# A change to a kernel

A Trainium2 kernel in Tile for eight cores. Each change is traced through the code before it is run; then its result is given, and at the end why.

## The inputs

From the reference program:

~~~python
kernel_name = 'mk_prb_d2_jaxref_r4_730af6'
~~~

The reference program's inputs, by name, type and shape, before any split over the cores:

~~~text
L0_attn_x: bfloat16 [1, 4096, 256]
L0_attn_W_q: bfloat16 [256, 256]
L0_attn_W_k: bfloat16 [256, 256]
L0_attn_W_v: bfloat16 [256, 256]
L0_attn_W_g: bfloat16 [256, 256]
L0_attn_W_o: bfloat16 [256, 256]
L0_attn_log_decay: bfloat16 [256]
L0_ffn_expert_sel: bfloat16 [16, 256]
L0_ffn_keys: bfloat16 [16, 256, 128]
L0_ffn_values: bfloat16 [16, 128, 256]
L1_attn_Wg: bfloat16 [4, 256, 256]
L1_attn_bg: bfloat16 [4, 256]
L1_attn_Wv: bfloat16 [4, 256, 256]
L1_attn_bv: bfloat16 [4, 256]
L1_attn_Wd: bfloat16 [4, 256, 256]
L1_attn_bd: bfloat16 [4, 256]
L1_attn_gate_W: bfloat16 [256, 4]
L1_ffn_gate_w: bfloat16 [8, 256]
L1_ffn_gate_b: bfloat16 [8]
L1_ffn_expert_bias: bfloat16 [8]
L1_ffn_w1: bfloat16 [8, 256, 1024]
L1_ffn_b1: bfloat16 [8, 1024]
L1_ffn_w2: bfloat16 [8, 1024, 256]
L1_ffn_b2: bfloat16 [8, 256]
~~~

## The kernel

This version passes the check below.

~~~python
from contextlib import ExitStack
import concourse.bass as bass
import concourse.tile as tile
from concourse import mybir
from concourse.libnrt import PhysicalAddress
from concourse.replica_groups import get_dma_mask_from_physical, logical_to_physical_core_id
BF = mybir.dt.bfloat16
F32 = mybir.dt.float32
F16 = mybir.dt.float16
I32 = mybir.dt.int32
A = mybir.AluOpType
ACT = mybir.ActivationFunctionType
AX = mybir.AxisListType
NT = 4
NB = 15
NS = NB * 64
PAIRS = [(0, 1), (2, 3), (4, 8), (5, 9), (6, 10), (7, 11), (12, 13), (14,)]
PAIR_LO = [(0, 3, 128, 0), (3, 3, 64, 320), (6, 2, 128, 768)]
PAIR_HI = [(0, 2, 128, 0), (2, 4, 64, 448), (6, 2, 128, 768)]
GROUPS = [list(range(8))]
def input_shard_spec():
    return {"L0_attn_x": (None, ("core_a", "core_b", "hbm"), None)}
def kernel(tc, ins, outs):
    nc = tc.nc
    ins = {k: v[:] for k, v in ins.items()}
    out = outs[0]
    x_in = ins["L0_attn_x"]
    pid = nc.vector.partition_id()
    with ExitStack() as st:
        cp = st.enter_context(tc.sbuf_pool(name="const", bufs=1))
        wp = st.enter_context(tc.sbuf_pool(name="work", bufs=1))
        sp = st.enter_context(tc.sbuf_pool(name="stream", bufs=3))
        zp = st.enter_context(tc.sbuf_pool(name="zs", bufs=4))
        dp = st.enter_context(tc.tile_pool(name="dram", bufs=1, space=bass.MemoryType.DRAM))
        pm = st.enter_context(tc.psum_pool(name="pm", bufs=4))
        pa = st.enter_context(tc.psum_pool(name="pa", bufs=1))
        ps = st.enter_context(tc.psum_pool(name="ps", bufs=2))
        def sb(shape, dt, name, pool=wp, tag=None):
            return pool.tile(shape, dt, name=name, tag=tag or name)
        def mm(o, l, r, start, stop):
            return nc.tensor.matmul(o, l, r, start=start, stop=stop, skip_group_check=True)
        def after(later, earlier):
            tc.add_manual_dep(later.ins, earlier.ins.name, mybir.DependencyInfo(mybir.DependencyClass.NoSync, mybir.DependencyReason.DATA), reason="queue order")
        x = sb([128, NT, 256], BF, "x")
        xr = x_in[0].rearrange("(j p) d -> p j d", p=128)
        nc.sync.dma_start(out=x[:, 0:2], in_=xr[:, 0:2])
        nc.scalar.dma_start(out=x[:, 2:4], in_=xr[:, 2:4])
        W5 = sb([128, 5, 2, 256], BF, "W5", cp)
        w5 = {}
        for i, n in enumerate(("q", "k", "g", "v", "o")):
            src = ins["L0_attn_W_" + n]
            w5[n] = W5[:, i]
            nc.sync.dma_start(out=w5[n], in_=src.rearrange("(o p) d -> p o d", p=128) if n == "o" else src.rearrange("(p o) d -> p o d", o=2))
        sm24 = sb([24, 256], BF, "sm24", cp)
        nc.scalar.dma_start(out=sm24[0:16, :], in_=ins["L0_ffn_expert_sel"])
        nc.scalar.dma_start(out=sm24[16:24, :], in_=ins["L1_ffn_gate_w"])
        ld = sb([128, 1], BF, "ld", cp)
        nc.scalar.dma_start(out=ld[:], in_=ins["L0_attn_log_decay"][0:1].partition_broadcast(128))
        keys = sb([128, 16, 2, 128], BF, "keys", tag="T4a")
        for q in range(2):
            nc.sync.dma_start(out=keys[:, q * 8:(q + 1) * 8], in_=ins["L0_ffn_keys"][q * 8:(q + 1) * 8].rearrange("e (p k) h -> p e k h", k=2))
        vals = sb([128, 16, 256], BF, "vals", tag="T4b")
        nc.sync.dma_start(out=vals[:], in_=ins["L0_ffn_values"].rearrange("e h v -> h e v"))
        ones = sb([128, 128], BF, "ones", cp)
        nc.vector.memset(ones[:], 1.0)
        mhalf = sb([128, NT], F32, "mhalf", cp)
        nc.vector.memset(mhalf[:], -0.5)
        warm = sb([128, 1], F32, "warm", cp)
        nc.scalar.activation(out=warm[:], in_=mhalf[:, 0:1], func=ACT.Sigmoid)
        pw = ps.tile([128, 4, 128], F32, name="pt")
        for i in range(8):
            mm(pw[:], ones[:], ones[:].unsqueeze(1).broadcast_to([128, 4, 128]), start=True, stop=True)
        ident = sb([128, 128], BF, "ident", cp)
        nc.gpsimd.affine_select(out=ident[:], in_=ones[:], pattern=[[1, 128]], compare_op=A.is_equal, fill=0.0, base=0, channel_multiplier=-1)
        class LN:
            def __init__(self, src, name):
                self.src = src
                self.xn = sb([128, NT, 256], BF, name + "xn")
                self.xT = sb([128, 2, 512], BF, name + "xT")
                self.mv = sb([128, NT, 2], F32, name + "mv")
                self.rs = sb([128, NT], F32, name + "rs")
            def stats(self, js):
                for j in js:
                    st6 = sp.tile([128, 6], F32, name="st6")
                    nc.vector.bn_stats(out=st6[:], in_=self.src[:, j])
                    nc.vector.bn_aggr(out=self.mv[:, j], in_=st6[:])
                s = slice(js[0], js[-1] + 1)
                nc.vector.tensor_scalar(out=self.rs[:, s], in0=self.mv[:, s, 1], scalar1=1e-5, scalar2=None, op0=A.add)
                nc.gpsimd.tensor_tensor(out=self.rs[:, s], in0=self.rs[:, s], in1=mhalf[:, s], op=A.pow)
            def norm(self, js, copy):
                for j in js:
                    nc.vector.tensor_scalar(out=self.xn[:, j], in0=self.src[:, j], scalar1=self.mv[:, j, 0:1], scalar2=self.rs[:, j:j + 1], op0=A.subtract, op1=A.mult)
                n = len(js)
                ptt = ps.tile([128, 2, n, 128], BF, name="pt")
                for i, j in enumerate(js):
                    for k in range(2):
                        nc.tensor.transpose(ptt[:, k, i], self.xn[:, j, k::2], ident[:])
                return copy(out=self.xT[:, :, js[0] * 128:(js[-1] + 1) * 128], in_=ptt[:].rearrange("p k j t -> p k (j t)"))
        smT = sb([128, 2, 24], BF, "smT", cp)
        pt = ps.tile([128, 2, 24], BF, name="pt")
        for k in range(2):
            nc.tensor.transpose(pt[:, k], sm24[:, k::2], ident[0:24, 0:24])
        nc.scalar.copy(out=smT[:], in_=pt[:])
        Msb = sb([128, 2, 256], BF, "Msb", cp)
        pM = pm.tile([128, 2, 256], F32, name="mm")
        for d1 in range(2):
            for o in range(2):
                mm(pM[:, d1], w5["q"][:, o, d1::2], w5["k"][:, o], start=(d1 == 0 and o == 0), stop=(d1 == 1 and o == 1))
        nc.scalar.copy(out=Msb[:], in_=pM[:])
        ln1 = LN(x, "a")
        for js in ((0, 1), (2, 3)):
            ln1.stats(js)
        ln1.norm((0, 1), nc.scalar.copy)
        last_x = ln1.norm((2, 3), nc.vector.tensor_copy)
        xT = ln1.xT
        wT = {}
        for n in ("v", "g", "o"):
            t = sb([128, 2, 256], BF, "wT_" + n, cp)
            pt = ps.tile([128, 2, 256], BF, name="pt")
            for o in range(2):
                for k in range(2):
                    nc.tensor.transpose(pt[:, k, o * 128:(o + 1) * 128], w5[n][:, o, k::2], ident[:])
            (nc.scalar.copy if n == "g" else nc.vector.tensor_copy)(out=t[:], in_=pt[:])
            wT[n] = t
        m01 = sb([128, 128], BF, "m01", cp)
        nc.gpsimd.affine_select(out=m01[:], in_=ones[:], pattern=[[1, 128]], compare_op=A.is_ge, fill=0.0, base=0, channel_multiplier=-1)
        nc.gpsimd.affine_select(out=m01[:], in_=m01[:], pattern=[[-32, 4], [0, 32]], compare_op=A.is_ge, fill=0.0, base=0, channel_multiplier=1)
        dec = sb([128, 1], F32, "dec", cp)
        nc.scalar.activation(out=dec[:], in_=ld[:], func=ACT.Sigmoid)
        dmask = sb([128, 128], F32, "dmask", cp)
        dstep = sb([128, 128], F32, "dstep", cp)
        ds_ = nc.vector.tensor_scalar(out=dstep[:], in0=m01[:], scalar1=dec[:], scalar2=None, op0=A.mult)
        after(ds_, last_x)
        nc.vector.tensor_tensor_scan(out=dmask[:], data0=dstep[:], data1=ident[:], initial=0.0, op0=A.mult, op1=A.add)
        U = sb([128, 128], BF, "U", cp)
        nc.gpsimd.affine_select(out=U[:], in_=ones[:], pattern=[[1, 128]], compare_op=A.is_ge, fill=0.0, base=-1, channel_multiplier=-1)
        def iota(shape, dt, name, pattern, base, cm):
            t = sb(shape, dt, name, cp)
            nc.gpsimd.iota(t[:], pattern=pattern, base=base, channel_multiplier=cm, allow_small_or_imprecise_dtypes=True)
            return t
        iot = iota([128, NS], F16, "iot", [[1, NS]], 0, 0)
        k64 = iota([128, 7], F32, "k64", [[64, 7]], 64, 0)
        e64 = iota([128, 8], F32, "e64", [[64, 8]], 0, 0)
        sidx = sb([128, 8], F32, "sidx", cp)
        sid2 = sb([128, 8], F32, "sid2", cp)
        for t, runs in ((sidx, PAIR_LO), (sid2, PAIR_HI)):
            for lo, n, step, base in runs:
                nc.gpsimd.iota(t[:, lo:lo + n], pattern=[[step, n]], base=base, channel_multiplier=1, allow_small_or_imprecise_dtypes=True)
        nc.gpsimd.tensor_copy(out=sidx[64:128], in_=sid2[64:128])
        bidx = iota([128, 8], F32, "bidx", [[1, 8]], 0, 0)
        rsel = sb([128, 8, 9], BF, "rsel", cp)
        nc.gpsimd.affine_select(out=rsel[:], in_=ones[:, 0:72].rearrange("p (r i) -> p r i", i=9), pattern=[[1, 8], [-1, 9]], compare_op=A.is_equal, fill=0.0, base=0, channel_multiplier=0)
        rev = iota([128, 8], F32, "rev", [[-1, 8]], 8, 0)
        id16 = sb([128, 128], F16, "id16", cp)
        nc.gpsimd.tensor_copy(out=id16[:], in_=ident[:])
        f8 = sb([64, 8], F32, "f8", cp)
        f8_ = nc.vector.tensor_reduce(out=f8[:], in_=ident[0:64, 0:64].rearrange("p (e f) -> p f e", e=8), axis=AX.X, op=A.add)
        e8 = sb([64, 8], F32, "e8", cp)
        e8_ = nc.vector.tensor_reduce(out=e8[:], in_=ident[0:64, 0:64].rearrange("p (e f) -> p e f", e=8), axis=AX.X, op=A.add)
        nc.vector.tensor_tensor(out=e8[:], in0=e8[:], in1=bidx[0:64], op=A.mult)
        after(f8_, ds_)
        after(e8_, f8_)
        mysel = sb([128, 9], BF, "mysel", cp)
        my_ = nc.vector.tensor_copy(out=mysel[:], in_=rsel[:].rearrange("p r i -> p (r i)")[:, bass.ds(pid * 9, 9)])
        after(my_, e8_)
        pdv = sb([64, 1], F32, "pdv", cp)
        nc.vector.tensor_reduce(out=pdv[:], in_=e8[:], axis=AX.X, op=A.add)
        b24 = sb([24, 128], BF, "b24", cp)
        for i, n in enumerate(("bg", "bv", "bd")):
            nc.gpsimd.dma_start(out=b24[i * 8:(i + 1) * 8, :], in_=ins["L1_attn_" + n].rearrange("m (h p) -> (m h) p", p=128))
        b1n = sb([64, 128], BF, "b1n", cp)
        nc.gpsimd.dma_start(out=b1n[:], in_=ins["L1_ffn_b1"].rearrange("e (f p) -> (e f) p", p=128))
        b2 = sb([8, 256], BF, "b2", cp)
        nc.gpsimd.dma_start(out=b2[:], in_=ins["L1_ffn_b2"])
        gW = sb([128, 2, 4], BF, "gW", cp)
        nc.gpsimd.dma_start(out=gW[:], in_=ins["L1_attn_gate_W"].rearrange("(p k) m -> p k m", k=2))
        gb = sb([1, 2, 8], BF, "gb", cp)
        nc.gpsimd.dma_start(out=gb[:, 0], in_=ins["L1_ffn_gate_b"].unsqueeze(0))
        nc.gpsimd.dma_start(out=gb[:, 1], in_=ins["L1_ffn_expert_bias"].unsqueeze(0))
        bT = sb([128, 88], F32, "bT", cp)
        r1 = sb([128, NT, 256], F32, "r1")
        for j in range(NT):
            nc.gpsimd.tensor_scalar(out=r1[:, j], in0=x[:, j], scalar1=ln1.mv[:, j, 0:1], scalar2=ln1.rs[:, j:j + 1], op0=A.subtract, op1=A.mult)
            nc.gpsimd.tensor_tensor(out=r1[:, j], in0=r1[:, j], in1=x[:, j], op=A.add)
        selT = sb([16, 512], BF, "selT")
        p = pm.tile([128, 512], F32, name="mm")
        for k in range(2):
            mm(p[0:16, :], smT[:, k, 0:16], xT[:, k], start=(k == 0), stop=(k == 1))
        nc.scalar.activation(out=selT[:], in_=p[0:16, :], func=ACT.Sigmoid)
        wa = {}
        for n in ("Wg", "Wv", "Wd"):
            wa[n] = sb([128, 4, 2, 256], BF, "a" + n, cp)
        def load_wa(m2, names=("Wg", "Wv", "Wd")):
            return [nc.sync.dma_start(out=wa[n][:, m2 * 2:m2 * 2 + 2], in_=ins["L1_attn_" + n][m2 * 2:m2 * 2 + 2].rearrange("m (p k) e -> p m k e", k=2)) for n in names]
        selb = [sb([128, 8, 512], BF, f"selb{i}", tag=("T10", "S0")[i]) for i in range(2)]
        sel_d = dp.tile([16, 512], BF, name="sel_d")
        load_wa(0, ("Wg",))
        nc.sync.dma_start(out=sel_d[:], in_=selT[:])
        for q in range(4):
            last_sel = nc.sync.dma_start(out=selb[q // 2][:, q % 2 * 4:q % 2 * 4 + 4], in_=sel_d[q * 4:(q + 1) * 4, :].flatten().partition_broadcast(128))
        def after_sel(d):
            after(d, last_sel)
        for d in load_wa(0, ("Wv", "Wd")) + load_wa(1):
            after_sel(d)
        w1 = sb([128, 8, 2, 1024], BF, "w1", cp)
        w2 = sb([128, 8, 8, 256], BF, "w2", cp)
        for e in range(0, 8, 2):
            after_sel(nc.sync.dma_start(out=w1[:, e:e + 2], in_=ins["L1_ffn_w1"][e:e + 2].rearrange("e (p k) f -> p e k f", k=2)))
            after_sel(nc.sync.dma_start(out=w2[:, e:e + 2], in_=ins["L1_ffn_w2"][e:e + 2].rearrange("e (f p) d -> p e f d", p=128)))
        YT = sb([128, 2, 512], BF, "YT")
        gate = sb([128, 2, 512], BF, "gate")
        for o in range(2):
            p = pm.tile([128, 512], F32, name="mm")
            for k in range(2):
                mm(p[:], Msb[:, k, o::2], xT[:, k], start=(k == 0), stop=(k == 1))
            (nc.vector.tensor_copy if o else nc.scalar.copy)(out=YT[:, o], in_=p[:])
        V = sb([128, NT, 256], BF, "V")
        for j2 in range(2):
            p = pm.tile([128, 2, 256], F32, name="mm")
            for j in range(2):
                for k in range(2):
                    jj = j2 * 2 + j
                    mm(p[:, j], xT[:, k, jj * 128:(jj + 1) * 128], wT["v"][:, k], start=(j == 0 and k == 0), stop=(j == 1 and k == 1))
            nc.vector.tensor_copy(out=V[:, j2 * 2:j2 * 2 + 2], in_=p[:])
        for o in range(2):
            p = pm.tile([128, 512], F32, name="mm")
            for k in range(2):
                mm(p[:], wT["g"][:, k, o * 128:(o + 1) * 128], xT[:, k], start=(k == 0), stop=(k == 1))
            nc.scalar.activation(out=gate[:, o], in_=p[:], func=ACT.Sigmoid)
        ST = sb([128, NT, 128], BF, "ST")
        p = pm.tile([128, NT, 128], F32, name="mm")
        for j in range(NT):
            for k in range(2):
                mm(p[:, j], xT[:, k, j * 128:(j + 1) * 128], YT[:, k, j * 128:(j + 1) * 128], start=(j == 0 and k == 0), stop=(j == NT - 1 and k == 1))
        nc.vector.tensor_tensor(out=ST[:], in0=p[:], in1=dmask[:].unsqueeze(1).broadcast_to([128, NT, 128]), op=A.mult)
        gO = sb([128, 2, 512], BF, "gO")
        for o in range(2):
            p = pm.tile([128, NT, 128], F32, name="mm")
            for j in range(NT):
                mm(p[:, j], V[:, j, o * 128:(o + 1) * 128], ST[:, j], start=(j == 0), stop=(j == NT - 1))
            nc.vector.tensor_tensor(out=gO[:, o], in0=p[:].rearrange("p j t -> p (j t)"), in1=gate[:, o], op=A.mult)
        acc = [pa.tile([128, 2, 256], F32, name=f"acc{i}") for i in range(2)]
        scT = sb([128, 16, 512], BF, "scT", tag="T2")
        x1 = sb([128, NT, 256], F32, "x1")
        ln2 = LN(x1, "b")
        xT2 = ln2.xT
        def scores(hf):
            ts = slice(hf * 256, hf * 256 + 256)
            for e2 in range(8):
                p = pm.tile([128, 2, 256], F32, name="mm")
                for i in range(2):
                    for k in range(2):
                        mm(p[:, i], keys[:, e2 * 2 + i, k], xT[:, k, ts], start=(i == 0 and k == 0), stop=(i == 1 and k == 1))
                o = scT[:, e2 * 2:e2 * 2 + 2, ts]
                sl = selb[e2 // 4][:, e2 % 4 * 2:e2 % 4 * 2 + 2, ts]
                if e2 % 2 or (hf == 0 and e2 < 4):
                    nc.scalar.activation(out=o, in_=p[:], func=ACT.Relu)
                    nc.vector.tensor_tensor(out=o, in0=o, in1=sl, op=A.mult)
                else:
                    nc.vector.scalar_tensor_tensor(out=o, in0=p[:], scalar=0.0, in1=sl, op0=A.max, op1=A.mult)
        def val(j):
            for o in range(2):
                mm(acc[j // 2][:, j % 2], gO[:, o, j * 128:(j + 1) * 128], wT["o"][:, o], start=(j % 2 == 0 and o == 0), stop=False)
            for e in range(16):
                last = mm(acc[j // 2][:, j % 2], scT[:, e, j * 128:(j + 1) * 128], vals[:, e], start=False, stop=(e == 15))
            return last
        def resid(j):
            nc.vector.tensor_tensor(out=x1[:, j], in0=acc[j // 2][:, j % 2], in1=r1[:, j], op=A.add)
        def ln2_of(j):
            resid(j)
            ln2.stats((j,))
            ln2.norm((j,), nc.scalar.copy)
        scores(0)
        for j in range(2):
            v_ = val(j)
            if j == 0:
                first_val = v_
            ln2_of(j)
        pt = ps.tile([128, 88], BF, name="pt")
        btr = nc.tensor.transpose(pt[:, 0:24], b24[:], ident[0:24, 0:24])
        after(btr, first_val)
        nc.tensor.transpose(pt[:, 24:88], b1n[:], ident[0:64, 0:64])
        nc.scalar.copy(out=bT[:], in_=pt[:])
        scores(1)
        for j in range(2, 4):
            val(j)
            ln2_of(j)
        xn2 = ln2.xn
        lg = sb([128, NT, 12], F32, "lg")
        p = pa.tile([128, NT, 12], F32, name="plg", tag="acc0")
        for j in range(NT):
            for k in range(2):
                mm(p[:, j, 0:8], xT2[:, k, j * 128:(j + 1) * 128], smT[:, k, 16:24], start=(j == 0 and k == 0), stop=False)
                mm(p[:, j, 8:12], xT2[:, k, j * 128:(j + 1) * 128], gW[:, k], start=False, stop=False)
            for i in range(2):
                mm(p[:, j, 0:8], ones[0:1, :], gb[:, i], start=False, stop=(j == NT - 1 and i == 1))
        nc.vector.tensor_copy(out=lg[:], in_=p[:])
        def top1(v, n, name):
            mx = sb([128, NT], F32, name + "mx")
            c = sb([128, NT, n], F32, name + "c")
            m2 = sb([128, NT], F32, name + "m2")
            hot = sb([128, NT, n], BF if n == 8 else F32, name + "h")
            def b(t):
                return t[:].unsqueeze(2).broadcast_to([128, NT, n])
            nc.vector.tensor_reduce(out=mx[:], in_=v, axis=AX.X, op=A.max)
            nc.vector.tensor_tensor(out=c[:], in0=v, in1=b(mx), op=A.is_equal)
            nc.vector.tensor_tensor(out=c[:], in0=c[:], in1=rev[:, 8 - n:8].unsqueeze(1).broadcast_to([128, NT, n]), op=A.mult)
            nc.vector.tensor_reduce(out=m2[:], in_=c[:], axis=AX.X, op=A.max)
            nc.vector.tensor_tensor(out=hot[:], in0=c[:], in1=b(m2), op=A.is_equal)
            return mx, hot
        _, oh = top1(lg[:, :, 0:8], 8, "oh")
        pr = pa.tile([128, NT + 1, 8], F32, name="prk", tag="acc1")
        seq = []
        for j in range(NT):
            seq += [(j, ones, i) for i in range(j)] + [(j, U, j)]
        seq += [(NT, ones, i) for i in range(NT)]
        for n, (j, l, i) in enumerate(seq):
            mm(pr[:, j], l[:], oh[:, i], start=(n == 0), stop=(n == len(seq) - 1))
        rk = sb([128, NT + 1, 8], F32, "rk")
        nc.vector.tensor_copy(out=rk[:], in_=pr[:])
        ge = sb([128, 8, 7], F32, "ge")
        nc.vector.tensor_tensor(out=ge[:], in0=rk[:, NT].unsqueeze(2).broadcast_to([128, 8, 7]), in1=k64[:].unsqueeze(1).broadcast_to([128, 8, 7]), op=A.is_gt)
        ob = sb([128, 8], F32, "ob")
        nc.vector.tensor_reduce(out=ob[:], in_=ge[:], axis=AX.X, op=A.add)
        oi = sb([128, 8], F32, "oi")
        nc.vector.tensor_tensor_scan(out=oi[:], data0=ob[:], data1=ob[:], initial=0.0, op0=A.add, op1=A.bypass)
        le = sb([64, 7, 8], F32, "le")
        nc.vector.tensor_tensor(out=le[:], in0=oi[0:64].unsqueeze(1).broadcast_to([64, 7, 8]), in1=bidx[0:64, 0:7].unsqueeze(2).broadcast_to([64, 7, 8]), op=A.is_le)
        ef = sb([64, 7], F32, "ef")
        nc.vector.tensor_reduce(out=ef[:], in_=le[:], axis=AX.X, op=A.add)
        eidx = sb([1, 7], I32, "eidx")
        nc.vector.tensor_scalar(out=eidx[:], in0=ef[0:1], scalar1=7.0, scalar2=None, op0=A.min)
        cst = sb([128, 8], F32, "cst")
        nc.vector.tensor_tensor(out=cst[:], in0=oi[:], in1=ob[:], op=A.subtract)
        nc.vector.tensor_scalar(out=cst[:], in0=cst[:], scalar1=64.0, scalar2=448.0, op0=A.mult, op1=A.add)
        nc.vector.tensor_tensor(out=cst[:], in0=cst[:], in1=e64[:], op=A.subtract)
        def b8(t):
            return t[:].unsqueeze(1).broadcast_to([128, NT, 8])
        po = sb([128, NT, 8], F32, "po")
        nc.vector.scalar_tensor_tensor(out=po[:], in0=rk[:, 0:NT], scalar=64.0, in1=b8(cst), op0=A.is_ge, op1=A.mult)
        nc.vector.tensor_tensor(out=po[:], in0=po[:], in1=rk[:, 0:NT], op=A.add)
        nc.vector.tensor_tensor(out=po[:], in0=po[:], in1=b8(e64), op=A.add)
        nc.vector.tensor_tensor(out=po[:], in0=po[:], in1=oh[:], op=A.mult)
        pos = sb([128, NT], F32, "pos")
        nc.vector.tensor_reduce(out=pos[:], in_=po[:], axis=AX.X, op=A.add)
        pos16 = sb([128, NT], F16, "pos16")
        nc.vector.tensor_copy(out=pos16[:], in_=pos[:])
        P = []
        for j in range(NT):
            t = sb([128, NS], BF, f"P{j}", tag=("YT", "gate", "V", "gO")[j])
            last_P = nc.vector.tensor_scalar(out=t[:], in0=iot[:], scalar1=pos[:, j:j + 1], scalar2=None, op0=A.is_equal)
            P.append(t)
        W = [None] * NB
        ovb = sb([128, 7, 8], F32, "ovb")
        for e in range(8):
            W[e] = (w1[:, e], w2[:, e], bT[:, 24 + e * 8:32 + e * 8], e * 64)
        stags = ["T4a", "T4b", "S0"]
        def load_overflow(b):
            rv = nc.sync.value_load(eidx[0:1, b:b + 1], min_val=0, max_val=7)
            if b < 3:
                sg = sb([128, 4096], BF, f"sg{b}", tag=stags[b])
                a1 = sg[:, 0:2048].rearrange("p (k f) -> p k f", k=2)
                a2 = sg[:, 2048:4096].rearrange("p (f d) -> p f d", f=8)
            else:
                a1, a2 = w1[:, b - 3], w2[:, b - 3]
            nc.sync.dma_start(out=a1, in_=ins["L1_ffn_w1"][bass.ds(rv, 1)].rearrange("o (p k) f -> p (o k) f", k=2))
            nc.sync.dma_start(out=a2, in_=ins["L1_ffn_w2"][bass.ds(rv, 1)].rearrange("o (f p) d -> p (o f) d", p=128))
            W[8 + b] = (a1, a2, ovb[:, b], 512 + b * 64)
        for b in range(3):
            load_overflow(b)
        g4 = lg[:, :, 8:12]
        t1, h1 = top1(g4, 4, "g1")
        g4b = sb([128, NT, 4], F32, "g4b")
        nc.vector.scalar_tensor_tensor(out=g4b[:], in0=h1[:], scalar=-3e38, in1=g4, op0=A.mult, op1=A.add)
        t2, h2 = top1(g4b[:], 4, "g2")
        dlt = sb([128, NT], F32, "dlt")
        wA = sb([128, NT], F32, "wA")
        wB = sb([128, NT], F32, "wB")
        nc.vector.tensor_tensor(out=dlt[:], in0=t1[:], in1=t2[:], op=A.subtract)
        nc.scalar.activation(out=wA[:], in_=dlt[:], func=ACT.Sigmoid)
        nc.scalar.activation(out=wB[:], in_=dlt[:], func=ACT.Sigmoid, scale=-1.0)
        comb = sb([128, NT, 4], BF, "comb")
        nc.vector.tensor_tensor(out=h1[:], in0=h1[:], in1=wA[:].unsqueeze(2).broadcast_to([128, NT, 4]), op=A.mult)
        nc.vector.tensor_tensor(out=h2[:], in0=h2[:], in1=wB[:].unsqueeze(2).broadcast_to([128, NT, 4]), op=A.mult)
        nc.vector.tensor_tensor(out=comb[:], in0=h1[:], in1=h2[:], op=A.add)
        hA = sb([128, 2, 8, 512], BF, "hA", tag="T2")
        hs, Ac = hA[:, 0], hA[:, 1]
        snd = sb([128, 2, 8], F32, "snd")
        rcv = sb([128, 8, 16], F32, "rcv")
        SRC = (("Wg", ACT.Sigmoid), ("Wv", ACT.Tanh), ("Wd", ACT.Sigmoid))
        Z = [None] * 8
        last_scan = None
        def proj(c, lo, hi):
            m, h = c // 2, c % 2
            if Z[c] is None:
                Z[c] = [zp.tile([128, 512], F32 if n == "Wd" else BF, name="z" + n) for n, _ in SRC] + [zp.tile([128, 512], BF, name="xs")]
            n_ = hi - lo
            if n_ == 512:
                pz = [pm.tile([128, 512], F32, name="mm")[:] for _ in SRC]
            else:
                pgv = pm.tile([128, 2, 256], F32, name="mm")
                pd = pm.tile([128, 256], F32, name="mm")
                pz = [pgv[:, 0], pgv[:, 1], pd[:]]
            for i, (n, f) in enumerate(SRC):
                packed = n_ < 512 and i < 2
                for k in range(2):
                    mm(pz[i], wa[n][:, m, k, h * 128:(h + 1) * 128], xT2[:, k, lo:hi], start=(k == 0 and not (packed and i == 1)), stop=(k == 1 and not (packed and i == 0)))
            for i, (n, f) in enumerate(SRC):
                nc.scalar.activation(out=Z[c][i][:, lo:hi], in_=pz[i], func=f, bias=bT[:, i * 8 + c:i * 8 + c + 1])
            zg, zv, a, xs = (t[:, lo:hi] for t in Z[c])
            nc.vector.tensor_tensor(out=xs, in0=zg, in1=zv, op=A.mult)
            nc.scalar.activation(out=a, in_=a, func=ACT.Copy, scale=0.998, bias=0.001)
        def scan(c):
            nonlocal last_scan
            a, xs = Z[c][2], Z[c][3]
            for i in (nc.vector.tensor_tensor_scan(out=hs[:, c], data0=a[:], data1=xs[:], initial=0.0, op0=A.mult, op1=A.add), nc.vector.tensor_tensor_scan(out=Ac[:, c], data0=a[:], data1=a[:], initial=1.0, op0=A.mult, op1=A.bypass)):
                last_scan = i
                if c < 4:
                    after(i, last_P)
            nc.scalar.copy(out=snd[:, :, c], in_=hA[:, :, c, 511])
            for i in range(2):
                nc.gpsimd.tensor_tensor(out=hA[:, i, c], in0=hA[:, i, c], in1=combb[:, c // 2], op=A.mult)
        for c in range(3):
            proj(c, 0, 256)
        for c in range(3):
            proj(c, 256, 512)
        proj(3, 0, 512)
        ev = [sb([128, 8, 256], BF, f"ev{j}", cp, tag=("aWg", "aWv", "aWd", "W5")[j]) for j in range(NT)]
        car = sb([128, 3, 8, 9], F32, "car")
        nc.vector.memset(car[:, 0:2], 0.0)
        cin = sb([128, 8], F32, "cin")
        dg = sb([128, 8, 128], BF, "dg", tag="axn")
        def carries():
            cc = st.enter_context(tc.collective(replica_groups=GROUPS, shared_outs=[rcv[:]] + [t[:] for t in ev], sems=1 + NT))
            cc.remote_dma_broadcast_einops(rcv[:], snd[:].rearrange("p i c -> p (i c)"), remote_sem=cc.sems[0], repeat="R p f -> S p R f")
            cc.wait_inc(cc.sems[0], 16, acquire=[rcv[:]])
            for i in range(2):
                nc.vector.tensor_copy(out=car[:, 1 - i, :, 1:9], in_=rcv[:, :, i * 8:i * 8 + 8].rearrange("p r c -> p c r"))
            cf = [car[:, i].rearrange("p c r -> p (c r)") for i in range(3)]
            nc.vector.tensor_tensor_scan(out=cf[2], data0=cf[0], data1=cf[1], initial=0.0, op0=A.mult, op1=A.add)
            nc.vector.tensor_tensor(out=car[:, 2], in0=car[:, 2], in1=mysel[:].unsqueeze(1).broadcast_to([128, 8, 9]), op=A.mult)
            nc.vector.tensor_reduce(out=cin[:], in_=car[:, 2], axis=AX.X, op=A.add)
            for c in range(8):
                if c % 3 < 2:
                    nc.vector.tensor_scalar(out=dg[:, c], in0=ident[:], scalar1=cin[:, c:c + 1], scalar2=None, op0=A.mult)
                else:
                    nc.scalar.activation(out=dg[:, c], in_=ident[:], func=ACT.Copy, scale=cin[:, c:c + 1])
            return cc
        xg = [sb([128, NS], BF, f"xg{k}", tag=("x", "axT")[k]) for k in range(2)]
        for lo, hi in ((0, 512), (512, NS)):
            for k in range(2):
                p = pm.tile([128, 512], F32, name="mm")
                for j in range(NT):
                    mm(p[:, 0:hi - lo], xn2[:, j, k::2], P[j][:, lo:hi], start=(j == 0), stop=(j == NT - 1))
                nc.scalar.copy(out=xg[k][:, lo:hi], in_=p[:, 0:hi - lo])
        y = sb([128, 8, 256], BF, "y")
        nc.gpsimd.memset(y[64:128, 7], 0.0)
        def up(b):
            a1, a2, bias, lo = W[b]
            ph = pm.tile([128, 8, 64], F32, name="mm")
            for f in range(8):
                for k in range(2):
                    mm(ph[:, f], a1[:, k, f * 128:(f + 1) * 128], xg[k][:, lo:lo + 64], start=(f == 0 and k == 0), stop=(f == 7 and k == 1))
            hb = sp.tile([128, 8, 64], BF, name="hb")
            nc.vector.tensor_tensor(out=hb[:], in0=ph[:], in1=bias.unsqueeze(2).broadcast_to([128, 8, 64]), op=A.add)
            hT = sp.tile([128, 8, 64], BF, name="hT")
            nc.scalar.activation(out=hT[:], in_=hb[:], func=ACT.Relu)
            return hT
        def down(s_, hts):
            py = ps.tile([128, 256], F32, name="pt")
            for f in range(8):
                for i, hT in enumerate(hts):
                    mm(py[i * 64:(i + 1) * 64], hT[:, f], W[PAIRS[s_][i]][1][:, f], start=(f == 0), stop=(f == 7))
            n = 64 * len(hts)
            nc.scalar.copy(out=y[0:n, s_], in_=py[0:n])
        prev = None
        eh = sb([64, 7], F32, "eh")
        nc.vector.tensor_scalar(out=eh[:], in0=ef[:], scalar1=pdv[:], scalar2=None, op0=A.is_equal)
        bsel = sb([64, 7, 8], BF, "bsel")
        nc.vector.tensor_tensor(out=bsel[:], in0=eh[:].unsqueeze(2).broadcast_to([64, 7, 8]), in1=f8[:].unsqueeze(1).broadcast_to([64, 7, 8]), op=A.mult)
        pbs = pa.tile([128, 7, 8], F32, name="pbs", tag="acc0")
        mm(pbs[:], b1n[:], bsel[:], start=True, stop=True)
        nc.scalar.copy(out=ovb[:], in_=pbs[:])
        ohT = sb([8, 512], BF, "ohT", tag="selT")
        pt = ps.tile([8, 512], BF, name="pt")
        for j in range(NT):
            nc.tensor.transpose(pt[:, j * 128:(j + 1) * 128], oh[:, j], ident[:])
        nc.scalar.copy(out=ohT[:], in_=pt[:])
        pb = pa.tile([128, NT, 128], F32, name="ppos", tag="acc1")
        for j in range(NT):
            mm(pb[:, j], pos16[:, j:j + 1].broadcast_to([128, 128]), id16[:], start=(j == 0), stop=(j == NT - 1))
        posb = sb([128, 512], F16, "posb", tag="ST")
        nc.scalar.copy(out=posb[:], in_=pb[:].rearrange("p j t -> p (j t)"))
        combb = sb([128, 4, 512], BF, "combb", tag="r1")
        for m in range(4):
            p = pa.tile([128, NT, 128], F32, name=f"pcb{m}", tag=f"acc{m % 2}")
            for j in range(NT):
                mm(p[:, j], comb[:, j, m:m + 1].broadcast_to([128, 128]), ident[:], start=(j == 0), stop=(j == NT - 1))
            nc.scalar.copy(out=combb[:, m], in_=p[:].rearrange("p j t -> p (j t)"))
        scan(0)
        for s_ in range(8):
            hts = [up(b) for b in PAIRS[s_]]
            if prev is not None:
                down(s_ - 1, prev)
                if s_ < 3:
                    load_overflow(1 + 2 * s_)
                    load_overflow(2 + 2 * s_)
            prev = hts
            for c in range(1 + 2 * s_, min(8, 3 + 2 * s_)):
                if c >= 4:
                    proj(c, 0, 512)
                scan(c)
            if s_ == 3:
                cc = carries()
        down(7, prev)
        PT = sb([128, 8, 512], BF, "PT", tag="T10")
        for s_ in range(8):
            pt_ = nc.vector.tensor_scalar(out=PT[:, s_], in0=posb[:], scalar1=sidx[:, s_:s_ + 1], scalar2=None, op0=A.is_equal)
            after(pt_, last_scan)
        acc2 = [pa.tile([128, 2, 256], F32, name=f"acc{i}") for i in range(2)]
        for j in range(NT):
            ts = slice(j * 128, (j + 1) * 128)
            o = acc2[j % 2][:, j // 2]
            mm(o, ohT[:, ts], b2[:], start=(j < 2), stop=False)
            for c in range(8):
                h = c % 2
                mm(o[:, h * 128:(h + 1) * 128], hs[:, c, ts], ident[:], start=False, stop=False)
            for s_ in range(8):
                mm(o, PT[:, s_, ts], y[:, s_], start=False, stop=False)
            for c in range(8):
                h = c % 2
                mm(o[:, h * 128:(h + 1) * 128], Ac[:, c, ts], dg[:, c], start=False, stop=(c == 7 and j >= 2))
            nc.vector.tensor_tensor(out=ev[j][:, 0], in0=o, in1=x1[:, j], op=A.add)
        outr = out[0].rearrange("(r j p) d -> j p r d", r=8, p=128)
        for arm in tc.SwitchCoreId([mybir.EngineType.Pool, mybir.EngineType.SP]):
            r = arm.logical % 8
            first = arm.logical - r
            phys = [logical_to_physical_core_id(first + q, arm.node_id_4) for q in range(8)]
            masks = [get_dma_mask_from_physical(ph, phys[0]) for ph in phys]
            if r:
                pa_ = PhysicalAddress.from_phys(phys[0], node_id=arm.node_id_4)
                for j in range(NT):
                    cc.remote_dma(ev[j][:, r], ev[j][:, 0], remote_sem=cc.sems[1 + j], pid=pa_.pnc, routing_id=pa_.rid, dma_engine_mask=masks[r])
            else:
                for j in range(NT):
                    cc.wait_inc(cc.sems[1 + j], sum(m.bit_count() for m in masks[1:]), acquire=[ev[j][:]])
                for j in range(NT):
                    nc.sync.dma_start(out=outr[j], in_=ev[j][:])
~~~

## The check

Each version is built for the chip and then run in the instruction-level simulator with its race detector on. The run must end, and the outputs must be finite and agree with the reference within bounds. A version can fail by a data race, a semaphore race, a deadlock, NaN or inf, wrong values, a read of memory that it has not written, or a refusal by the build. The simulator fills memory that was never written with NaN and refuses most reads of bytes that still belong to an earlier tile. Tile gives a tile its slot at its first write; tiles of one tag take their slots in the order in which the code first writes them, while other ready work may be reordered; a deadlock over slots is found when the kernel is built.

## Change 1, to the kernel above

~~~diff
--- before.py
+++ after.py
@@ -14,9 +14,17 @@
 NT = 4
 NB = 15
 NS = NB * 64
-PAIRS = [(0, 1), (2, 3), (4, 8), (5, 9), (6, 10), (7, 11), (12, 13), (14,)]
-PAIR_LO = [(0, 3, 128, 0), (3, 3, 64, 320), (6, 2, 128, 768)]
-PAIR_HI = [(0, 2, 128, 0), (2, 4, 64, 448), (6, 2, 128, 768)]
+PAIRS = [range(b, min(b + 2, NB)) for b in range(0, NB, 2)]
+class Pinned:
+    on = False
+    def __init__(self, tc, engine):
+        self.tc, self.engine = tc, engine
+    def __getattr__(self, name):
+        call = getattr(self.engine, name)
+        def pinned(*args, **kw):
+            ins = call(*args, **kw)
+            return self.tc.keep_in_program_order(ins) if Pinned.on else ins
+        return pinned
 GROUPS = [list(range(8))]
 def input_shard_spec():
     return {"L0_attn_x": (None, ("core_a", "core_b", "hbm"), None)}
@@ -24,6 +32,8 @@
     nc = tc.nc
     ins = {k: v[:] for k, v in ins.items()}
     out = outs[0]
+    Pinned.on = False
+    PE, DVE, AC = (Pinned(tc, e) for e in (nc.tensor, nc.vector, nc.scalar))
     x_in = ins["L0_attn_x"]
     pid = nc.vector.partition_id()
     with ExitStack() as st:
@@ -38,7 +48,7 @@
         def sb(shape, dt, name, pool=wp, tag=None):
             return pool.tile(shape, dt, name=name, tag=tag or name)
         def mm(o, l, r, start, stop):
-            return nc.tensor.matmul(o, l, r, start=start, stop=stop, skip_group_check=True)
+            return PE.matmul(o, l, r, start=start, stop=stop, skip_group_check=True)
         def after(later, earlier):
             tc.add_manual_dep(later.ins, earlier.ins.name, mybir.DependencyInfo(mybir.DependencyClass.NoSync, mybir.DependencyReason.DATA), reason="queue order")
         x = sb([128, NT, 256], BF, "x")
@@ -141,12 +151,7 @@
         iot = iota([128, NS], F16, "iot", [[1, NS]], 0, 0)
         k64 = iota([128, 7], F32, "k64", [[64, 7]], 64, 0)
         e64 = iota([128, 8], F32, "e64", [[64, 8]], 0, 0)
-        sidx = sb([128, 8], F32, "sidx", cp)
-        sid2 = sb([128, 8], F32, "sid2", cp)
-        for t, runs in ((sidx, PAIR_LO), (sid2, PAIR_HI)):
-            for lo, n, step, base in runs:
-                nc.gpsimd.iota(t[:, lo:lo + n], pattern=[[step, n]], base=base, channel_multiplier=1, allow_small_or_imprecise_dtypes=True)
-        nc.gpsimd.tensor_copy(out=sidx[64:128], in_=sid2[64:128])
+        sidx = iota([128, 8], F32, "sidx", [[128, 8]], 0, 1)
         bidx = iota([128, 8], F32, "bidx", [[1, 8]], 0, 0)
         rsel = sb([128, 8, 9], BF, "rsel", cp)
         nc.gpsimd.affine_select(out=rsel[:], in_=ones[:, 0:72].rearrange("p (r i) -> p r i", i=9), pattern=[[1, 8], [-1, 9]], compare_op=A.is_equal, fill=0.0, base=0, channel_multiplier=0)
@@ -389,7 +394,6 @@
         rcv = sb([128, 8, 16], F32, "rcv")
         SRC = (("Wg", ACT.Sigmoid), ("Wv", ACT.Tanh), ("Wd", ACT.Sigmoid))
         Z = [None] * 8
-        last_scan = None
         def proj(c, lo, hi):
             m, h = c // 2, c % 2
             if Z[c] is None:
@@ -406,18 +410,16 @@
                 for k in range(2):
                     mm(pz[i], wa[n][:, m, k, h * 128:(h + 1) * 128], xT2[:, k, lo:hi], start=(k == 0 and not (packed and i == 1)), stop=(k == 1 and not (packed and i == 0)))
             for i, (n, f) in enumerate(SRC):
-                nc.scalar.activation(out=Z[c][i][:, lo:hi], in_=pz[i], func=f, bias=bT[:, i * 8 + c:i * 8 + c + 1])
+                AC.activation(out=Z[c][i][:, lo:hi], in_=pz[i], func=f, bias=bT[:, i * 8 + c:i * 8 + c + 1])
             zg, zv, a, xs = (t[:, lo:hi] for t in Z[c])
-            nc.vector.tensor_tensor(out=xs, in0=zg, in1=zv, op=A.mult)
-            nc.scalar.activation(out=a, in_=a, func=ACT.Copy, scale=0.998, bias=0.001)
+            DVE.tensor_tensor(out=xs, in0=zg, in1=zv, op=A.mult)
+            AC.activation(out=a, in_=a, func=ACT.Copy, scale=0.998, bias=0.001)
         def scan(c):
-            nonlocal last_scan
             a, xs = Z[c][2], Z[c][3]
-            for i in (nc.vector.tensor_tensor_scan(out=hs[:, c], data0=a[:], data1=xs[:], initial=0.0, op0=A.mult, op1=A.add), nc.vector.tensor_tensor_scan(out=Ac[:, c], data0=a[:], data1=a[:], initial=1.0, op0=A.mult, op1=A.bypass)):
-                last_scan = i
-                if c < 4:
-                    after(i, last_P)
-            nc.scalar.copy(out=snd[:, :, c], in_=hA[:, :, c, 511])
+            DVE.tensor_tensor_scan(out=hs[:, c], data0=a[:], data1=xs[:], initial=0.0, op0=A.mult, op1=A.add)
+            DVE.tensor_tensor_scan(out=Ac[:, c], data0=a[:], data1=a[:], initial=1.0, op0=A.mult, op1=A.bypass)
+        def weigh(c):
+            nc.gpsimd.tensor_copy(out=snd[:, :, c], in_=hA[:, :, c, 511])
             for i in range(2):
                 nc.gpsimd.tensor_tensor(out=hA[:, i, c], in0=hA[:, i, c], in1=combb[:, c // 2], op=A.mult)
         for c in range(3):
@@ -427,32 +429,33 @@
         proj(3, 0, 512)
         ev = [sb([128, 8, 256], BF, f"ev{j}", cp, tag=("aWg", "aWv", "aWd", "W5")[j]) for j in range(NT)]
         car = sb([128, 3, 8, 9], F32, "car")
-        nc.vector.memset(car[:, 0:2], 0.0)
+        DVE.memset(car[:, 0:2], 0.0)
         cin = sb([128, 8], F32, "cin")
         dg = sb([128, 8, 128], BF, "dg", tag="axn")
         def carries():
             cc = st.enter_context(tc.collective(replica_groups=GROUPS, shared_outs=[rcv[:]] + [t[:] for t in ev], sems=1 + NT))
             cc.remote_dma_broadcast_einops(rcv[:], snd[:].rearrange("p i c -> p (i c)"), remote_sem=cc.sems[0], repeat="R p f -> S p R f")
             cc.wait_inc(cc.sems[0], 16, acquire=[rcv[:]])
+            return cc
+        def carry_in():
             for i in range(2):
-                nc.vector.tensor_copy(out=car[:, 1 - i, :, 1:9], in_=rcv[:, :, i * 8:i * 8 + 8].rearrange("p r c -> p c r"))
+                DVE.tensor_copy(out=car[:, 1 - i, :, 1:9], in_=rcv[:, :, i * 8:i * 8 + 8].rearrange("p r c -> p c r"))
             cf = [car[:, i].rearrange("p c r -> p (c r)") for i in range(3)]
-            nc.vector.tensor_tensor_scan(out=cf[2], data0=cf[0], data1=cf[1], initial=0.0, op0=A.mult, op1=A.add)
-            nc.vector.tensor_tensor(out=car[:, 2], in0=car[:, 2], in1=mysel[:].unsqueeze(1).broadcast_to([128, 8, 9]), op=A.mult)
-            nc.vector.tensor_reduce(out=cin[:], in_=car[:, 2], axis=AX.X, op=A.add)
+            DVE.tensor_tensor_scan(out=cf[2], data0=cf[0], data1=cf[1], initial=0.0, op0=A.mult, op1=A.add)
+            DVE.tensor_tensor(out=car[:, 2], in0=car[:, 2], in1=mysel[:].unsqueeze(1).broadcast_to([128, 8, 9]), op=A.mult)
+            DVE.tensor_reduce(out=cin[:], in_=car[:, 2], axis=AX.X, op=A.add)
             for c in range(8):
                 if c % 3 < 2:
-                    nc.vector.tensor_scalar(out=dg[:, c], in0=ident[:], scalar1=cin[:, c:c + 1], scalar2=None, op0=A.mult)
+                    DVE.tensor_scalar(out=dg[:, c], in0=ident[:], scalar1=cin[:, c:c + 1], scalar2=None, op0=A.mult)
                 else:
-                    nc.scalar.activation(out=dg[:, c], in_=ident[:], func=ACT.Copy, scale=cin[:, c:c + 1])
-            return cc
+                    AC.activation(out=dg[:, c], in_=ident[:], func=ACT.Copy, scale=cin[:, c:c + 1])
         xg = [sb([128, NS], BF, f"xg{k}", tag=("x", "axT")[k]) for k in range(2)]
-        for lo, hi in ((0, 512), (512, NS)):
+        def gather(lo, hi):
             for k in range(2):
                 p = pm.tile([128, 512], F32, name="mm")
                 for j in range(NT):
                     mm(p[:, 0:hi - lo], xn2[:, j, k::2], P[j][:, lo:hi], start=(j == 0), stop=(j == NT - 1))
-                nc.scalar.copy(out=xg[k][:, lo:hi], in_=p[:, 0:hi - lo])
+                AC.copy(out=xg[k][:, lo:hi], in_=p[:, 0:hi - lo])
         y = sb([128, 8, 256], BF, "y")
         nc.gpsimd.memset(y[64:128, 7], 0.0)
         def up(b):
@@ -462,9 +465,9 @@
                 for k in range(2):
                     mm(ph[:, f], a1[:, k, f * 128:(f + 1) * 128], xg[k][:, lo:lo + 64], start=(f == 0 and k == 0), stop=(f == 7 and k == 1))
             hb = sp.tile([128, 8, 64], BF, name="hb")
-            nc.vector.tensor_tensor(out=hb[:], in0=ph[:], in1=bias.unsqueeze(2).broadcast_to([128, 8, 64]), op=A.add)
+            DVE.tensor_tensor(out=hb[:], in0=ph[:], in1=bias.unsqueeze(2).broadcast_to([128, 8, 64]), op=A.add)
             hT = sp.tile([128, 8, 64], BF, name="hT")
-            nc.scalar.activation(out=hT[:], in_=hb[:], func=ACT.Relu)
+            AC.activation(out=hT[:], in_=hb[:], func=ACT.Relu)
             return hT
         def down(s_, hts):
             py = ps.tile([128, 256], F32, name="pt")
@@ -472,65 +475,114 @@
                 for i, hT in enumerate(hts):
                     mm(py[i * 64:(i + 1) * 64], hT[:, f], W[PAIRS[s_][i]][1][:, f], start=(f == 0), stop=(f == 7))
             n = 64 * len(hts)
-            nc.scalar.copy(out=y[0:n, s_], in_=py[0:n])
-        prev = None
+            AC.copy(out=y[0:n, s_], in_=py[0:n])
         eh = sb([64, 7], F32, "eh")
-        nc.vector.tensor_scalar(out=eh[:], in0=ef[:], scalar1=pdv[:], scalar2=None, op0=A.is_equal)
+        DVE.tensor_scalar(out=eh[:], in0=ef[:], scalar1=pdv[:], scalar2=None, op0=A.is_equal)
         bsel = sb([64, 7, 8], BF, "bsel")
-        nc.vector.tensor_tensor(out=bsel[:], in0=eh[:].unsqueeze(2).broadcast_to([64, 7, 8]), in1=f8[:].unsqueeze(1).broadcast_to([64, 7, 8]), op=A.mult)
+        DVE.tensor_tensor(out=bsel[:], in0=eh[:].unsqueeze(2).broadcast_to([64, 7, 8]), in1=f8[:].unsqueeze(1).broadcast_to([64, 7, 8]), op=A.mult)
         pbs = pa.tile([128, 7, 8], F32, name="pbs", tag="acc0")
         mm(pbs[:], b1n[:], bsel[:], start=True, stop=True)
-        nc.scalar.copy(out=ovb[:], in_=pbs[:])
+        AC.copy(out=ovb[:], in_=pbs[:])
         ohT = sb([8, 512], BF, "ohT", tag="selT")
         pt = ps.tile([8, 512], BF, name="pt")
         for j in range(NT):
-            nc.tensor.transpose(pt[:, j * 128:(j + 1) * 128], oh[:, j], ident[:])
-        nc.scalar.copy(out=ohT[:], in_=pt[:])
+            PE.transpose(pt[:, j * 128:(j + 1) * 128], oh[:, j], ident[:])
+        AC.copy(out=ohT[:], in_=pt[:])
         pb = pa.tile([128, NT, 128], F32, name="ppos", tag="acc1")
         for j in range(NT):
             mm(pb[:, j], pos16[:, j:j + 1].broadcast_to([128, 128]), id16[:], start=(j == 0), stop=(j == NT - 1))
         posb = sb([128, 512], F16, "posb", tag="ST")
-        nc.scalar.copy(out=posb[:], in_=pb[:].rearrange("p j t -> p (j t)"))
+        AC.copy(out=posb[:], in_=pb[:].rearrange("p j t -> p (j t)"))
         combb = sb([128, 4, 512], BF, "combb", tag="r1")
-        for m in range(4):
+        PT = sb([128, 8, 512], BF, "PT", tag="T10")
+        def comb_rows(m):
             p = pa.tile([128, NT, 128], F32, name=f"pcb{m}", tag=f"acc{m % 2}")
             for j in range(NT):
                 mm(p[:, j], comb[:, j, m:m + 1].broadcast_to([128, 128]), ident[:], start=(j == 0), stop=(j == NT - 1))
-            nc.scalar.copy(out=combb[:, m], in_=p[:].rearrange("p j t -> p (j t)"))
+            AC.copy(out=combb[:, m], in_=p[:].rearrange("p j t -> p (j t)"))
+        def place(s_):
+            DVE.tensor_scalar(out=PT[:, s_], in0=posb[:], scalar1=sidx[:, s_:s_ + 1], scalar2=None, op0=A.is_equal)
+        def tok(j):
+            return slice(j * 128, (j + 1) * 128), acc2[j % 2][:, j // 2]
+        def add_b2(j):
+            ts, o = tok(j)
+            mm(o, ohT[:, ts], b2[:], start=(j < 2), stop=False)
+        def add_hs(j, c):
+            ts, o = tok(j)
+            mm(o[:, c % 2 * 128:(c % 2 + 1) * 128], hs[:, c, ts], ident[:], start=False, stop=False)
+        def scatter(j, s_):
+            ts, o = tok(j)
+            mm(o, PT[:, s_, ts], y[:, s_], start=False, stop=False)
+        Pinned.on = True
+        gather(0, 512)
+        gather(512, NS)
         scan(0)
+        comb_rows(0)
+        comb_rows(1)
+        weigh(0)
+        H = {}
+        for b in (0, 1):
+            H[b] = up(b)
+        scan(1)
+        weigh(1)
+        comb_rows(2)
+        comb_rows(3)
+        for s_ in range(4):
+            proj(4 + s_, 0, 512)
+            down(s_, [H[b] for b in PAIRS[s_]])
+            if s_ < 2:
+                load_overflow(3 + 2 * s_)
+                load_overflow(4 + 2 * s_)
+            scan(2 + s_)
+            weigh(2 + s_)
+            for b in PAIRS[s_ + 1]:
+                H[b] = up(b)
+        acc2 = [pa.tile([128, 2, 256], F32, name=f"acc{i}") for i in range(2)]
+        for j in range(NT):
+            add_b2(j)
+        scan(6)
+        weigh(6)
+        for j in range(NT):
+            for c in range(3):
+                add_hs(j, c)
+        down(4, [H[b] for b in PAIRS[4]])
+        for b in PAIRS[5]:
+            H[b] = up(b)
+        scan(7)
+        weigh(7)
+        cc = carries()
+        for j in range(NT):
+            for c in range(3, 5):
+                add_hs(j, c)
+        down(5, [H[b] for b in PAIRS[5]])
+        for b in PAIRS[6]:
+            H[b] = up(b)
         for s_ in range(8):
-            hts = [up(b) for b in PAIRS[s_]]
-            if prev is not None:
-                down(s_ - 1, prev)
-                if s_ < 3:
-                    load_overflow(1 + 2 * s_)
-                    load_overflow(2 + 2 * s_)
-            prev = hts
-            for c in range(1 + 2 * s_, min(8, 3 + 2 * s_)):
-                if c >= 4:
-                    proj(c, 0, 512)
-                scan(c)
-            if s_ == 3:
-                cc = carries()
-        down(7, prev)
-        PT = sb([128, 8, 512], BF, "PT", tag="T10")
-        for s_ in range(8):
-            pt_ = nc.vector.tensor_scalar(out=PT[:, s_], in0=posb[:], scalar1=sidx[:, s_:s_ + 1], scalar2=None, op0=A.is_equal)
-            after(pt_, last_scan)
-        acc2 = [pa.tile([128, 2, 256], F32, name=f"acc{i}") for i in range(2)]
-        for j in range(NT):
-            ts = slice(j * 128, (j + 1) * 128)
-            o = acc2[j % 2][:, j // 2]
-            mm(o, ohT[:, ts], b2[:], start=(j < 2), stop=False)
-            for c in range(8):
-                h = c % 2
-                mm(o[:, h * 128:(h + 1) * 128], hs[:, c, ts], ident[:], start=False, stop=False)
-            for s_ in range(8):
-                mm(o, PT[:, s_, ts], y[:, s_], start=False, stop=False)
+            place(s_)
+        for j in range(NT):
+            for c in range(5, 7):
+                add_hs(j, c)
+        for j in range(NT):
+            for s_ in range(3):
+                scatter(j, s_)
+        down(6, [H[b] for b in PAIRS[6]])
+        H[14] = up(14)
+        for j in range(NT):
+            add_hs(j, 7)
+        for j in range(NT):
+            for s_ in range(3, 6):
+                scatter(j, s_)
+        carry_in()
+        down(7, [H[14]])
+        for j in range(NT):
+            scatter(j, 6)
+        for j in range(NT):
+            ts, o = tok(j)
+            scatter(j, 7)
             for c in range(8):
                 h = c % 2
                 mm(o[:, h * 128:(h + 1) * 128], Ac[:, c, ts], dg[:, c], start=False, stop=(c == 7 and j >= 2))
-            nc.vector.tensor_tensor(out=ev[j][:, 0], in0=o, in1=x1[:, j], op=A.add)
+            DVE.tensor_tensor(out=ev[j][:, 0], in0=o, in1=x1[:, j], op=A.add)
         outr = out[0].rearrange("(r j p) d -> j p r d", r=8, p=128)
         for arm in tc.SwitchCoreId([mybir.EngineType.Pool, mybir.EngineType.SP]):
             r = arm.logical % 8
~~~

### Trace

1. Hunks in order.
 - `PAIRS` becomes consecutive ranges and `Pinned` is added. `PE, DVE, AC` wrap three engines, and `mm` goes through `PE`.
 - `sidx` becomes one iota, and `sid2` and its copy are gone.
 - `last_scan` and its queue edges are gone. `scan` splits into `scan` and `weigh`, and the `snd` copy moves from ScalarE to Pool.
 - `carries` splits into send/wait and `carry_in`. `gather`, `comb_rows`, `place`, `tok`, `add_b2`, `add_hs` and `scatter` become functions.
 - The tail is reordered by hand under `Pinned.on = True`. Tags touched include mm, pt, acc0, acc1, hb, hT, the z tags, T2, T10, r1, axn.

2. Block placement. Does `PAIRS` still agree with `sidx`? Block b has `lo` = b*64: `e * 64` for experts, `512 + b * 64` for overflow. `range(b, min(b + 2, NB))` gives (0,1), (2,3), ..., (12,13), (14). `down` puts member i at partitions 64i of `y[:, s_]`, so partition p of pair s is row 128s + p. The iota `[[128, 8]], 0, 1` gives 128s + p. First: s=0, p=64 is 64, block 1. Middle: s=4, p=70 is 582, block 9 (576..639). Last: s=7, p=63 is 959, block 14. For s=7, p>=64 the values are 960..1023, which no token has, and `nc.gpsimd.memset(y[64:128, 7], 0.0)` makes those rows finite. The values are exact in F16, being under 2048. Agreement holds. The ranges support the indexing and `len(hts)` that `down` uses.

3. Overflow weights. `load_overflow(b)` for b>=3 overwrites `w1[:, b - 3]`. Could it replace an expert still to be read? Trip s_=0: `up(0)` and `up(1)` came before the loop, `down(0)` reads w2 0 and 1, then loads 3 and 4 write slots 0 and 1. Then `up(2)`, `up(3)`. Trip s_=1: `down(1)` reads slots 2 and 3, then loads 5 and 6 write slots 2 and 3. At s_=2 the guard `if s_ < 2` stops it. W[11] and W[12] are set at s_=0, W[13] and W[14] at s_=1. First uses are `PAIRS[5]` = (10, 11), (12, 13) and 14, all after the loop. W[8..10] come from the early `for b in range(3)`. All readers of the old weights precede their overwriters in trace order, which Tile turns into waits. `ovb` is copied from `pbs` before `up(8)`.

4. hT slots, three of them. `H` keeps tiles alive: is there a moment with four? 0,1 live; `down(0)` consumes them before `up(2)`, `up(3)`. At s_=3, `down(3)` consumes 6,7, then 8,9. Then `down(4)`; 10,11; `down(5)`; 12,13; `down(6)`; 14. Two at most, and every release precedes the next need.

5. z slots, four per tag. proj 0..3 fill them. `proj(4)` at s_=0 needs Z[0], released by `scan(0)`, which is earlier. `proj(5)` needs Z[1]: `scan(1)` is before the loop. `proj(6)` needs Z[2], scanned at s_=0; `proj(7)` needs Z[3], scanned at s_=1. Each `scan(2 + s_)` reads c=2..5, all projected by then; 6 and 7 follow the loop. Because each releasing instruction is earlier in program order on its own engine, pinning does not build a cycle here.

6. PSUM slots under pinning. mm has four: `gather` takes two per call and drains each by `AC.copy`; `proj` takes three, `up` one, each evacuated before the next allocation in text. pt has two, drained by the copy in `down`. acc0 passes plg, pbs, pcb0, pcb2, acc2[0]; acc1 passes prk, ppos, pcb1, pcb3, acc2[1]. `comb_rows(2)` waits on the copy of pcb0; on ScalarE that copy is after the four gather copies and before Relu 0, and none of these depends on `comb_rows(2)`. The `add_b2` calls follow all four row copies. The text is one order that satisfies everything, so pinning to it leaves no cycle.

7. Accumulation bits of acc2. `start=(j < 2)`: j=0 starts acc2[0], j=1 starts acc2[1]; j=2 and 3 write the other halves without it. The Trainium skill's PSUM page says a first matmul clears the bits of its whole 2 KiB bank, so j=2 overwrites clear columns and does not erase j=0. Is any `add_hs` before its `add_b2`? No, all four `add_b2` run first. No later start hits these banks: other PSUM tags own other banks. Counting contributions for j: hs c=0..2, 3..4, 5..6, 7 is eight; scatter s 0..2, 3..5, 6, 7 is eight; `Ac` eight. None is repeated or missing.

8. Early read. `DVE.tensor_tensor(out=ev[j][:, 0], in0=o, ...)` for j=0 reads acc2[0] before j=2 finishes. Could that collide with j=2's matmuls? The write of j=2 into the same tile comes after the read in trace order, and the bank tracking of Tile serialises that pair. Before the read the j=2 scatters have already gone into the other half; they are ordered too. The PSUM page permits a synchronised read of a partial sum.

9. Weighing. `weigh(c)` copies `hA[:, :, c, 511]` to `snd` before multiplying in place, so the raw carry is sent. The operands are SBUF, legal for Pool. Is `combb[:, c // 2]` written? Rows 0,1 precede `weigh(0)`; rows 2,3 precede the loop, and the first use of row 1 is c=2. `add_hs` for c 0..2 follows `weigh(6)`, 3..4 and 5..6 follow `weigh(7)`, 7 is last. So all read weighted values. Ac is weighted likewise before its use. The Pool instructions copy and multiply the same partitions, and Tile adds any wait.

10. Reads of y and PT. `scatter` 0..2 comes after `down(5)`; 3..5 after; 6 after `down(6)` and `down(7)`; 7 after `down(7)`. PT is written by `place` 0..7 before the first scatter. T10 was selb[0], whose last reads are in `scores`, long before. `posb` is written before pinning starts.

11. Collective. `carries()` runs after `proj(7)` and `weigh(7)`, so the aWg, aWv and aWd slots that `ev` inherits have had their last reader in the text. `rcv` is awaited with `acquire=[rcv[:]]` before `carry_in` reads it. Could the eight cores wait on one another? Nothing before the send depends on `rcv`, so likely no ring forms. `car[:, 0:2]` is zeroed earlier, and `dg` is written by `carry_in` before the `Ac` matmuls.

12. Names. `acc2` is a closure variable assigned before the first `tok`. No `last_scan` use remains; `last_P` is assigned but no longer read. `Pinned.on = False` at entry makes the early `mm` calls plain and their results usable in `after`. The definition of `keep_in_program_order` is not printed; the verdict does not rest on its hidden behaviour.

13. Weighing it. The riskiest access is the overwrite of `w1[:, 0:4]` by `load_overflow` amid the rearranged blocks; it is closed by `down(s_, ...)` standing before the loads under `if s_ < 2`. The interleaved accumulation is closed by `add_b2` with `start=(j < 2)` before all others. No fault was met; a pass is expected, the residual doubt lying with slot order under pinning.

Verdict before the run: it passes the check (chance of passing: 83 in 100).

### Result

The version passed the check.

## Why change 1 passed

A near version read memory that it had not written, or went out of bounds:

~~~text
concourse.bass_interp.WorkerFailure: Worker process crashed during simulation: 1 (exit code 1), 2 (exit code 1), 3 (exit code 1), 4 (exit code 1), 5 (exit code 1), 6 (exit code 1), 7 (exit code 1), 8 (exit code 1)
Worker 1 raised RuntimeError: Attempt to read data for sbuf tensor combb_901 (id: 146) accessed memory that's potentially conflicting with
- r1_274 (line 49, id: 52)
(The other workers' errors are in this exception's `raised`, and on stderr.)
~~~

From that version to this one:

~~~diff
--- before.py
+++ after.py
@@ -419,4 +419,5 @@
             DVE.tensor_tensor_scan(out=hs[:, c], data0=a[:], data1=xs[:], initial=0.0, op0=A.mult, op1=A.add)
             DVE.tensor_tensor_scan(out=Ac[:, c], data0=a[:], data1=a[:], initial=1.0, op0=A.mult, op1=A.bypass)
+        def weigh(c):
             nc.gpsimd.tensor_copy(out=snd[:, :, c], in_=hA[:, :, c, 511])
             for i in range(2):
@@ -519,8 +520,10 @@
         comb_rows(0)
         comb_rows(1)
+        weigh(0)
         H = {}
         for b in (0, 1):
             H[b] = up(b)
         scan(1)
+        weigh(1)
         comb_rows(2)
         comb_rows(3)
@@ -532,4 +535,5 @@
                 load_overflow(4 + 2 * s_)
             scan(2 + s_)
+            weigh(2 + s_)
             for b in PAIRS[s_ + 1]:
                 H[b] = up(b)
@@ -538,4 +542,5 @@
             add_b2(j)
         scan(6)
+        weigh(6)
         for j in range(NT):
             for c in range(3):
@@ -545,4 +550,5 @@
             H[b] = up(b)
         scan(7)
+        weigh(7)
         cc = carries()
         for j in range(NT):
~~~

It holds because every Pool multiply that reads `combb` stands, in the code, after the `AC.copy` that writes its row. `weigh(c)` reads `combb[:, c // 2]`. `comb_rows(0)` and `comb_rows(1)` come before `weigh(0)`, so row 0 (c = 0, 1) and row 1 (c = 2, 3) exist. `comb_rows(2)` and `comb_rows(3)` come before the loop, so rows 2 and 3 exist before `weigh(4)`, the first to need row 2.

In the near version the `snd` copy and both multiplies were still inside `scan`. Its `scan(0)` ran ahead of `comb_rows(0)`, so the first multiply read row 0 before any write of `combb`. Tile gives a slot at first write (stated in the check), and `combb` shares `tag="r1"` with `r1`. The read therefore met bytes that still belonged to the earlier tile: `combb_901`, "potentially conflicting with" `r1_274`. The message names this pair.

The lines that differ only split `weigh` from `scan` and place its calls, which pins the cause. In the kernel before the change, the loop `for m in range(4):` filled all four rows before `scan(0)`. Moving the row builds after `scan(0)` would have lost that protection; `weigh` restores it. What the near version would do on a chip is not run.

The trace in hindsight. Step 9 decided it: it asked whether `combb[:, c // 2]` is written and closed that with the order of `comb_rows` and `weigh`, the very order whose loss the near version's run shows. Step 13 ranked the `w1` overwrite as riskier.

Step 8 is false in "Before the read the j=2 scatters have already gone into the other half": only `scatter(2, 0)` to `scatter(2, 6)` have. `scatter(2, 7)` and its eight `Ac` matmuls stand after the j=0 read. Its conclusion survives, since those later writes are ordered after the read.

Step 6's "each evacuated before the next allocation in text" holds between calls but not within `proj(c, 0, 512)`, which fills three `mm` tiles before its first activation; three fit in the four slots, so its conclusion stands. Steps 5 and 6 lean on the unprinted `keep_in_program_order`, so step 12 claims too much in "the verdict does not rest on its hidden behaviour". The pass settles the doubt about slot order under pinning.

To carry over. When a change delays the writes of a tile that shares a tag with an earlier tile, check that every reader, including one buried in a helper such as `scan`, still stands after the first write of the row it reads.
